# Graph attention, then top-two routed expert feed-forward layers with final normalisation

A Trainium2 kernel in raw Bass, and a series of changes to it. Each change is traced through the code, then its result is given.

The kernel takes G graphs of 512 tokens, runs graph attention with normalisation on each, and scatters every token's row into HBM bins of its two chosen experts. A second phase walks NT = 8G + 15 tiles of 128 bin rows. For each tile the TensorEngine transposes and multiplies, the ScalarEngine copies and applies ReLU, the VectorEngine applies bias, gate weight and residual, and GpSimd scatters the rows to `results`. Once a graph's rows are complete, the sync engine loads them into a slot of `yy`, the TensorEngine sums the two expert rows into `bank[6]` or `bank[7]`, and the VectorEngine normalises them into `x_sb`, from which they are stored. Each engine has its own instruction stream, and explicit semaphore counts per tile, graph or buffer slot order all of them.

## The inputs

The reference program's inputs, by name, type and shape:

~~~text
x: float32 [16, 512, 128]
adj: int32 [16, 512, 512]
L0_gnn_W: float32 [128, 128]
L0_gnn_a_1: float32 [128, 1]
L0_gnn_a_2: float32 [128, 1]
L0_gnn_a_12: float32 [128, 128]
L0_gnn_W_1: float32 [128, 128]
L0_gnn_W_2: float32 [128, 128]
L0_ffn_gate_w: float32 [128, 16]
L0_ffn_gate_b: float32 [16]
L0_ffn_w1: float32 [16, 128, 256]
L0_ffn_b1: float32 [16, 256]
L0_ffn_w2: float32 [16, 256, 128]
L0_ffn_b2: float32 [16, 128]
L0_ffn_gamma: float32 [128]
L0_ffn_beta: float32 [128]
~~~

## The kernel

This version passes the check below. Parts that the changes do not touch are left out, as marked.

~~~python
from contextlib import ExitStack
import concourse.bass as bass
from concourse import mybir
F32 = mybir.dt.float32
BF16 = mybir.dt.bfloat16
I32 = mybir.dt.int32
U32 = mybir.dt.uint32
ALU = mybir.AluOpType
ACT = mybir.ActivationFunctionType
AX_X = mybir.AxisListType.X
P = 128
ALPHA = 0.2
NEG_INF = -9e15
EPS = 1e-5
FAR = 1 << 20
def graph_attention_and_routed_experts(nc, x, adj, W, a_1, a_2, a_12, W_1, W_2, gate_w, gate_b, w1, b1, w2, b2,
                                       gamma, beta, out):
    G, N, D = x.shape
    TPG = N // P
    TILES = G * TPG
    TOK = G * N
    E, _, F = w1.shape
    FC = F // P
    K = 2
    assert D == P and N == 512 and FC == 2 and E == 16
    META = 2
    ROW = D + META
    BIN = TOK + P
    PAD_ROW = E * BIN
    TU = 16
    XS = 16
    WS = 12
    NB = 6
    WF = 8
    XT = TOK * K // P + E
    NT = XT - 1
    XC = 2
    SEG = G * E
    XP = XT // XC
    assert XT % TU == 0
    TURNS = XT // TU
    YB = 6
    VB = 4
    RB = 4
    bins = nc.dram_tensor("expert_bins", (PAD_ROW + P, ROW), F32, kind="Internal").ap()
    results = nc.dram_tensor("expert_results", (TOK * K, D), F32, kind="Internal").ap()
    with ExitStack() as ctx:
        def sb(name, shape, dt=F32):
            return ctx.enter_context(nc.sbuf_tensor(name, shape, dt))
        def sem(name):
            return ctx.enter_context(nc.semaphore(name))
        bank = [ctx.enter_context(nc.psum_tensor(f"bank{i}", [P, 512], F32)) for i in range(8)]
        ident = sb("ident", [P, P])
        ident_bf = sb("ident_bf", [P, P], BF16)
# ... lines 55 to 66 left out
        WT = sb("WT", [P, D])
# ... lines 68 to 89 left out
        with ExitStack() as graph_only:
            adj_sb = graph_only.enter_context(nc.sbuf_tensor("adj_sb", [P, TPG, N], I32))
            no_edge = graph_only.enter_context(nc.sbuf_tensor("no_edge", [P, TPG, N], BF16))
            relu4 = graph_only.enter_context(nc.sbuf_tensor("relu4", [P, 2, N], F32))
            prob = graph_only.enter_context(nc.sbuf_tensor("prob", [P, TPG, N], F32))
# ... lines 95 to 123 left out
        PADC = 8
# ... lines 125 to 133 left out
        diag = sb("diag", [P, 2, XT])
        first_row_i = sb("first_row_i", [P, XT], I32)
        expert_i = sb("expert_i", [P, XT], I32)
        segment_i = sb("segment_i", [P, XT], I32)
        xg = sb("xg", [P, XS, ROW])
        xgT = sb("xgT", [P, NB, P])
        w1_cur = sb("w1_cur", [P, WS, F])
        hidT = sb("hidT", [P, NB, F])
        y = sb("y", [P, XS, D])
        final_mv = sb("final_mv", [P, VB, TPG, 2])
        final_var = sb("final_var", [P, VB, TPG])
        final_rstd = sb("final_rstd", [P, VB, TPG])
        final_root = sb("final_root", [P, VB, TPG])
        final_half = sb("final_half", [P, VB, TPG])
        s_early, s_gnn_w, s_late, s_const = sem("early_made"), sem("gnn_weights_loaded"), sem("late_loaded"), sem("constants_made")
        s_first_w, s_gate_w = sem("first_weights_loaded"), sem("gate_weights_loaded")
        s_M, s_u1, s_W21 = sem("query_weights_made"), sem("query_bias_steps"), sem("product_weights_centred")
        s_b1, s_b1_cols = sem("b1_transposed"), sem("b1_cols_copied")
        s_wt, s_wt_sb = sem("setup_matmul_done"), sem("setup_copied")
        s_x, s_adj = [sem(f"x_loaded_{u}") for u in range(3)], sem("adj_loaded")
        s_mask = sem("mask_made")
        s_bn, s_bn1, s_bn2 = sem("first_stats_made"), sem("feat_stats_made"), sem("row_stats_made")
        s_mv1, s_mv2 = sem("feat_variances_made"), sem("row_variances_made")
        s_rs1, s_rs2 = sem("feat_rstd_made"), sem("row_rstd_made")
        s_row_out, s_row_kept, s_slots = sem("row_out_copied"), sem("row_kept"), sem("slot_steps")
        s_pow = [sem("feat_rstd_step"), sem("row_rstd_step")]
# ... lines 160 to 174 left out
        s_padrow = sem("pad_tile_written")
        s_xg = [sem(f"tokens_loaded_{u}") for u in range(XS)]
        s_tx, s_xgt = sem("xgT_done"), sem("xgT_copied")
        s_mm1, s_hr = sem("hidden_done"), sem("hidden_relu_made")
        s_w1 = [sem(f"expert_w1_loaded_{u}") for u in range(WS)]
        s_mm2, s_y = sem("expert_out_done"), sem("expert_out_made")
        s_sc = [sem(f"results_scattered_{u}") for u in range(XS)]
        s_gap, s_gexp, s_biased = sem("gap_made"), sem("gate_exp_made"), sem("bias_added")
        s_yy = [sem(f"results_loaded_{u}") for u in range(YB)]
        s_fvar = sem("final_var_made")
        s_sum, s_fs, s_beta = sem("tokens_summed"), sem("final_stats"), sem("beta_added")
        s_centred, s_fmv, s_frs, s_fo = sem("final_centred"), sem("final_mean_var"), sem("final_rstd"), sem("final_made")
        s_root, s_newton = sem("final_root_made"), sem("final_rstd_steps")
        s_out = sem("out_stored")
        s_settled = {name: sem(f"waited_{name}") for name in ("Pool", "DVE")}
        def wait_for(eng, s, value):
            if not isinstance(value, int) or value > 0:
                eng.wait_ge(s, value)
        def settle(eng):
            eng.sem_inc(s_settled[eng.engine.name], 1)
        def tiles_of(array, k):
            return array[:, k * TPG:(k + 1) * TPG] if isinstance(k, int) else array[:, bass.ds(k * TPG, TPG)]
        def xg_of(k):
            return x_sb[:, k * TPG:(k + 1) * TPG, :] if isinstance(k, int) else x_sb[:, bass.ds(k * TPG, TPG), :]
        res_v = results.rearrange("(g i p k) d -> g p i (k d)", g=G, p=P, k=K)
        def load_results(eng, g):
            eng.dma_start(yy[:, g % YB, :, :], res_v[G - 1 - g]).then_inc(s_yy[g % YB], 16)
        def tile_at(array, k, i):
            t = k * TPG + i
            return array[:, bass.ds(t, 1)] if not isinstance(t, int) else array[:, t:t + 1]
        class Steps:
            def __init__(self, eng, s, turn, each, done=0):
                self.eng, self.s, self.turn, self.each, self.n = eng, s, turn, each, done
            def did(self, ins):
                ins.then_inc(self.s, 1)
                self.n += 1
            def wait(self):
                self.eng.wait_ge(self.s, self.turn * self.each + self.n)
            def end(self):
                assert self.n == self.each, (self.n, self.each)
        def turns(body, after=3):
            for k in range(-2, G + after):
                body(k, k % 2, k // 2)
        def has(k, back):
            return not isinstance(k, int) or 0 <= k - back < G
        named = [0]
        def int_registers(eng, table, at, n, high):
            named[0] += 1
            regs = [eng.alloc_register(f"{table.name}_{named[0]}_{i}") for i in range(n)]
            eng.reg_load(regs, table[0:1, bass.ds(at, n)] if not isinstance(at, int) else table[0:1, at:at + n])
            out = [nc.s_assert_within(eng.snap(r), 0, high, skip_runtime_bounds_check_because="made from counts")
                   for r in regs]
            return out, regs
        class TileNumbers:
            def __init__(self, eng, table, high):
                self.eng, self.table, self.high = eng, table, high
                self.held = {}
            def fetch(self, k):
                if k >= TURNS or k in self.held:
                    return
                old = self.held.pop(k - 2, None)
                if old is not None:
                    for r in old[1]:
                        self.eng.free_register(r)
                self.held[k] = int_registers(self.eng, self.table, k * TU, TU, self.high)
            def of(self, t):
                self.fetch(t // TU)
                return self.held[t // TU][0][t % TU]
            def ahead(self, t):
                if t % TU == TU // 2:
                    self.fetch(t // TU + 1)
        LAG = 2
        LOAD_AT, SUM_AT, STATS_AT, CENTRE_AT, ROOT_AT, FINAL_AT, STORE_AT = 38, 41, 38, 39, 44, 43, 53
        def graph_at(t, first):
            return (t - first) // 8 if t >= first and (t - first) % 8 == 0 and (t - first) // 8 < G else None
        def not_finished(t):
            done = (t - E - 7) // 8 + 1 if t >= E + 7 else 0
            return (G - done) * TPG * P * K
        def xT_of(t):
            return bank[t % NB][:, 0:P]
        def hidden_of(t, c):
            return bank[t % NB][:, (1 + c) * P:(2 + c) * P]
        def out_psum(t):
            return bank[t % NB][:, 3 * P:3 * P + D]
        def sums_of(g):
            return bank[NB + g % 2][:, :]
        def free_registers(eng, regs):
            for r in regs:
                eng.free_register(r)
        LATE = 5
        GATE_STEPS, SLOT_STEPS = 3, 3
        def bin_wait(eng, g):
            if g >= 0:
                eng.wait_ge(s_bin[g % RB], 16 * K * TPG * (g // RB + 1))
        def load_expert(eng, e, t):
            eng.dma_start(w1_cur[:, t % WS, :], w1[bass.ds(e, 1)].rearrange("a p f -> p (a f)")).then_inc(s_w1[t % WS], 16)
        block = ctx.enter_context(nc.Block())
        @block.sync
        def _(sp):
            x_v = x.rearrange("g (i p) d -> g p i d", p=P)
            adj_v = adj.rearrange("g (i p) j -> g p i j", p=P)
            def bcast(v, n):
                return v.rearrange("(a n) -> a n", a=1).to_broadcast((P, n))
            def load_x(g):
                sp.dma_start(xg_of(g), x_v[g]).then_inc(s_x[g % 3], 16)
            def load_adj(g):
                wait_for(sp, s_mask, g)
                sp.dma_start(adj_sb[:, :, :], adj_v[g]).then_inc(s_adj, 16)
# ... lines 283 to 314 left out
            def load_w1(t):
                wait_for(sp, s_mm1, t - WS + 1)
                load_expert(sp, experts.of(t), t)
            starts.fetch(0)
            experts.fetch(0)
            out_v = out.rearrange("g (i p) d -> g p i d", p=P)
            def store(g):
                sp.wait_ge(s_fo, g + 1)
                sp.dma_start(out_v[g], xg_of(g)).then_inc(s_out, 16)
            def load_sums(g):
                wait_for(sp, s_sum, g - YB + 1)
                load_results(sp, g)
            sp.wait_ge(s_pad, 16 * E)
            for g in range(G - RB, G):
                bin_wait(sp, g)
            for t in range(NT):
                row = starts.of(t)
# ... lines 332 to 336 left out
                    load_sums(graph_at(t, LOAD_AT))
                if graph_at(t, STORE_AT) is not None:
                    store(graph_at(t, STORE_AT))
                starts.ahead(t)
                experts.ahead(t)
            loaded = (NT - 1 - LOAD_AT) // 8 + 1
            stored = (NT - 1 - STORE_AT) // 8 + 1
            first = NT - XS
            for g in range(loaded, G):
                for t in range(first, 8 * g + E + 7):
                    sp.wait_ge(s_sc[t % XS], 16 * (t // XS + 1))
                first = 8 * g + E + 7
                load_sums(g)
                store(stored + g - loaded)
            for g in range(stored + G - loaded, G):
                store(g)
            sp.wait_ge(s_out, 16 * G)
        @block.gpsimd
        def _(pool):
            nc.gpsimd.memset(ident[:, :], 0.0)
            nc.gpsimd.memset(before_bf[:, :], 1.0)
            nc.gpsimd.memset(ones_bf[:, :], 1.0)
            nc.gpsimd.memset(ones[:, :], 1.0)
            nc.gpsimd.memset(half[:, :], -0.5)
            nc.gpsimd.memset(pad_rows[:, :], 0.0).then_inc(s_early, 1)
            pool.wait_ge(s_early, 1)
            nc.gpsimd.memset(pad_rows[:, D:D + 1].bitcast(U32), FAR)
            nc.gpsimd.affine_select(ident[:, :], ident[:, :], [[-1, P]], ALU.not_equal, 1.0, base=0,
                                    channel_multiplier=1)
            nc.gpsimd.affine_select(before_bf[:, :], before_bf[:, :], [[1, P]], ALU.is_gt, 0.0, base=0,
                                    channel_multiplier=-1).then_inc(s_early, 1)
            pool.wait_ge(s_early, 2)
            nc.gpsimd.tensor_copy(ident_bf[:, :], ident[:, :])
            nc.gpsimd.iota(expert_no[:, :], [[1, E]], base=0, channel_multiplier=0,
# ... lines 371 to 379 left out
            def rstds(o, n, made, done):
                pool.wait_ge(made, n)
                settle(pool)
                nc.gpsimd.tensor_scalar(var_eps[:, o:o + TPG], mv[:, o:o + TPG, 1:2].rearrange("p a b -> p (a b)"), EPS,
                                        None, ALU.add).then_inc(s_pow[o // TPG], 1)
                pool.wait_ge(s_pow[o // TPG], n)
                if o == 0:
                    wait_for(pool, s_feat, n - 1)
                nc.gpsimd.tensor_tensor(rstd[:, o:o + TPG], var_eps[:, o:o + TPG], half[:, o:o + TPG],
                                        ALU.pow).then_inc(done, 1)
            def scatter_row(g, i, j):
                r = g % RB
                nc.gpsimd.indirect_dma_start(bins, bass.IndirectOffsetOnAxis(ap=slots[:, r, i, j:j + 1], axis=0),
                                             row_out[:, r, j, i, :], None).then_inc(s_bin[r], 16)
            def after_masked(k, i):
                if has(k, 0):
                    pool.wait_ge(s_em, k * TPG + i + 1)
            def after_prob(k, n):
                if has(k, 0):
                    pool.wait_ge(s_exp, k * TPG + n)
            def body(k, b, h):
                if has(k, 4):
                    pool.wait_ge(s_slot, k - 3)
                    pool.wait_ge(s_row_out, k - 3)
                    settle(pool)
                    scatter_row(k - 4, 0, 0)
# ... lines 406 to 419 left out
                    scatter_row(k - 4, 2, 1)
                    after_masked(k, 3)
                    scatter_row(k - 4, 3, 0)
                    after_prob(k, 3)
                    scatter_row(k - 4, 3, 1)
            turns(body, 4)
            def scatter_results(t):
                pool.wait_ge(s_y, t + 1)
                nc.gpsimd.indirect_dma_start(results[0:not_finished(t), :],
                                             bass.IndirectOffsetOnAxis(ap=xg[:, t % XS, D:D + 1].bitcast(U32), axis=0),
                                             y[:, t % XS, :], None, bounds_check=not_finished(t) - 1,
                                             oob_is_err=False).then_inc(s_sc[t % XS], 16)
            for t in range(NT):
                scatter_results(t)
        @block.scalar
        def _(act):
            act.dma_start(W_sb[:, :], W).then_inc(s_first_w, 16)
            act.dma_start(a12_sb[:, :], a_12).then_inc(s_first_w, 16)
            act.preload_act_table(ACT.Exp)
            act.dma_start(W21[:, 0:D], W_2).then_inc(s_gnn_w, 16)
            act.dma_start(W21[:, D:2 * D], W_1).then_inc(s_gnn_w, 16)
            def copied(ins):
                ins.then_inc(s_wt_sb, 1)
            act.wait_ge(s_wt, 1)
            copied(nc.scalar.copy(WT[:, :], bank[0][:, 0:P]))
            copied(nc.scalar.copy(a12T[:, :], bank[0][:, P:2 * P]))
            act.wait_ge(s_wt, 2)
# ... lines 447 to 449 left out
            def pt_copy(g, i):
                n = g * TPG + i
                act.wait_ge(s_pt, n + 1)
                wait_for(act, s_pv, n - 1)
                nc.scalar.copy(probT[:, i % 2, :], bank[2 + i % 2][:, :]).then_inc(s_pto if i % 2 else s_pte, 1)
            def relu(k, i):
                act.wait_ge(s_s, k * TPG + i + 1)
                nc.scalar.activation(relu4[:, i % 2, :], bank[i % 2][:, :], ACT.Relu, scale=4.0).then_inc(s_relu, 1)
            def exps(k, i):
                act.wait_ge(s_em, k * TPG + i + 1)
                nc.scalar.activation(prob[:, i, :], prob[:, i, :], ACT.Exp, bias=row_min[:, i:i + 1], scale=-1.0,
                                     accum_out=tile_at(row_sum, k, i)).then_inc(s_exp, 1)
            def elu_exp(g):
                act.wait_ge(s_z, g + 1)
                nc.scalar.activation(z_exp[:, :, :], z[:, :, :], ACT.Exp).then_inc(s_e, 1)
            def rows_copy(g):
                act.wait_ge(s_x2t, g + 1)
                nc.scalar.copy(x2T[:, :], bank[7][:, :]).then_inc(s_x2t_sb, 1)
            def products_copy(k, b):
                for pair in range(2):
                    act.wait_ge(s_hv, 2 * k + pair + 1)
                    if pair == 0:
                        wait_for(act, s_z, k - 1)
                    nc.scalar.copy(vh[:, b, 2 * pair:2 * pair + 2, :].rearrange("p a b -> p (a b)"),
                                   bank[4 + pair][:, :]).then_inc(s_hv_sb, 1)
            def features_copy(g, b):
                act.wait_ge(s_ft, g + 1)
                nc.scalar.activation(featT[:, b, :], bank[4][:, :], ACT.Identity, bias=ones[:, 0:1]).then_inc(s_ft_sb, 1)
            def queries_copy(g, b):
                act.wait_ge(s_qt, g + 1)
                if g == 0:
                    act.wait_ge(s_u1, 2)
                nc.scalar.activation(qT[:, b, :], bank[5][:, :], ACT.Identity, bias=u1[:, :]).then_inc(s_qt_sb, 1)
            def rows_out(g):
                act.wait_ge(s_x2n, g + 1)
                nc.scalar.copy(row_out[:, g % RB, 1, :, 0:D], row_out[:, g % RB, 0, :, 0:D]).then_inc(s_row_out, 1)
            def features(g):
                act.wait_ge(s_fshift, g + 1)
                wait_for(act, s_ft, g)
                for c in range(TPG):
                    last = nc.scalar.activation(feat[:, c, :], x_sb[:, g * TPG + c, :], ACT.Identity,
                                                bias=feat_shift[:, c:c + 1], scale=rstd[:, c:c + 1])
                last.then_inc(s_feat, 1)
            def gate_exps(g):
                act.wait_ge(s_gap, g + 1)
                wait_for(act, s_slot, g)
                nc.scalar.activation(gate_exp[:, :], gap[:, :], ACT.Exp).then_inc(s_gexp, 1)
# ... lines 497 to 545 left out
            def x_copy(t):
                act.wait_ge(s_tx, t + 1)
                wait_for(act, s_mm1, t - NB + 1)
                nc.scalar.copy(xgT[:, t % NB, :], xT_of(t)).then_inc(s_xgt, 1)
            def hidden_relu(t):
                e = experts.of(t)
                act.wait_ge(s_mm1, t + 1)
                wait_for(act, s_mm2, t - NB + 1)
                for c in range(FC):
                    r = nc.scalar.activation(hidT[:, t % NB, c * P:(c + 1) * P], hidden_of(t, c), ACT.Relu,
                                             bias=b1_cols[:, bass.ds(e * FC + c, 1)])
                r.then_inc(s_hr, 1)
            def final_root_of(g):
                act.wait_ge(s_fvar, g + 1)
                nc.scalar.activation(final_root[:, g % VB, :], final_var[:, g % VB, :], ACT.Sqrt).then_inc(s_root, 1)
            act.preload_act_table(ACT.Sqrt)
            for step in range(NT + LAG):
                if step >= LAG:
                    hidden_relu(step - LAG)
                    experts.ahead(step - LAG)
                if step < NT:
                    x_copy(step)
                if graph_at(step, ROOT_AT) is not None:
                    final_root_of(graph_at(step, ROOT_AT))
            for g in range((NT + LAG - 1 - ROOT_AT) // 8 + 1, G):
                final_root_of(g)
        @block.tensor
        def _(pe):
            mm = nc.tensor.matmul
            pe.wait_ge(s_const, 1)
            pe.wait_ge(s_first_w, 16 * 4)
            nc.tensor.transpose(bank[0][:, 0:P], W_sb[:, :], ident[:, :])
            nc.tensor.transpose(bank[0][:, P:2 * P], a12_sb[:, :], ident[:, :]).then_inc(s_wt, 1)
            pe.wait_ge(s_wt_sb, 2)
            mm(bank[1][:, 0:D], a12T[:, :], WT[:, :], start=True, stop=True)
            mm(bank[1][:, D:D + 1], WT[:, :], a1_sb[:, :], start=True, stop=True)
            mm(bank[1][:, D + 1:D + 2], WT[:, :], a2_sb[:, :], start=True, stop=True).then_inc(s_wt, 1)
            pe.wait_ge(s_wt_sb, 3)
# ... lines 584 to 590 left out
            def prob_transposes(g, i):
                pe.wait_ge(s_exp, g * TPG + i + 1)
                wait_for(pe, s_pto if i % 2 else s_pte, g * 2 + i // 2)
                for c in range(TPG):
                    last = nc.tensor.transpose(bank[2 + i % 2][:, c * P:(c + 1) * P], prob[:, i, c * P:(c + 1) * P],
                                               ident[:, :])
                last.then_inc(s_pt, 1)
            def scores(k, b, i):
                if i == 0:
                    pe.wait_ge(s_mask, k + 1)
                    pe.wait_ge(s_qt_sb, k + 1)
                wait_for(pe, s_em, k * TPG + i - 1)
                mm(bank[i % 2][:, :], ident_bf[:, :], no_edge[:, i, :], start=True, stop=False)
                mm(bank[i % 2][:, :], qT[:, b, i * P:(i + 1) * P], featT[:, b, :], start=False, stop=True).then_inc(s_s, 1)
            def values(g, b, i):
                if i == 0:
                    wait_for(pe, s_z, g)
                    pe.wait_ge(s_hv_sb, 2 * g + 2)
                pe.wait_ge(s_pto if i % 2 else s_pte, g * 2 + i // 2 + 1)
                for c in range(TPG):
                    last = mm(bank[6][:, i * P:(i + 1) * P], probT[:, i % 2, c * P:(c + 1) * P], vh[:, b, c, 0:D],
                              start=(c == 0), stop=(c == TPG - 1))
                last.then_inc(s_pv, 1)
            def ranks(g):
                pe.wait_ge(s_member, g + 1)
                for a in range(TPG + 1):
                    o = bank[7][:, E * (a + 1):E * (a + 2)]
                    for c in range(a):
                        last = mm(o, ones_bf[:, :], member[:, c, :], start=(c == 0), stop=(a == TPG and c == a - 1))
                    if a < TPG:
                        last = mm(o, before_bf[:, :], member[:, a, :], start=(a == 0), stop=True)
                last.then_inc(s_rank, 1)
# ... lines 623 to 632 left out
            def rows_transposes(g):
                pe.wait_ge(s_x2n, g + 1)
                wait_for(pe, s_slot, g)
                for c in range(TPG):
                    last = nc.tensor.transpose(bank[7][:, c * P:(c + 1) * P], row_out[:, g % RB, 0, c, 0:D], ident[:, :])
                last.then_inc(s_x2t, 1)
            def logits(g):
                pe.wait_ge(s_x2t_sb, g + 1)
                if g == 0:
                    pe.wait_ge(s_gate_w, 16 * 2)
                for c in range(TPG):
                    last = mm(bank[7][:, E * (c + 1):E * (c + 2)], x2T[:, c * P:(c + 1) * P], gate_sb[:, :],
                              start=True, stop=True)
                last.then_inc(s_logit, 1)
            def features_transposes(g):
                pe.wait_ge(s_feat, g + 1)
                wait_for(pe, s_hv_sb, 2 * g - 1)
                for i in range(TPG):
                    last = nc.tensor.transpose(bank[4][:, i * P:(i + 1) * P], feat[:, i, :], ident[:, :])
                last.then_inc(s_ft, 1)
            def queries(g, b):
                pe.wait_ge(s_ft_sb, g + 1)
                wait_for(pe, s_hv_sb, 2 * g)
                mm(bank[5][:, :], M_sb[:, :], featT[:, b, :], start=True, stop=True).then_inc(s_qt, 1)
# ... lines 657 to 688 left out
                    values(k - 1, 1 - b, 2)
                    values(k - 1, 1 - b, 3)
            turns(body)
            pe.wait_ge(s_late, 16 * LATE)
            nc.tensor.transpose(bank[1][:, 0:E * FC], b1_rows[:, :], ident[0:E * FC, 0:E * FC]).then_inc(s_b1, 1)
            pe.wait_ge(s_diag, 1)
            for j in range(2):
                last = mm(bank[0][:, j * XT:(j + 1) * XT], ones[0:XP, :], diag[0:XP, j, :], start=True, stop=True)
            last.then_inc(s_spread, 1)
            pe.wait_ge(s_tab_done, 1)
            pe.wait_ge(s_b1_cols, 1)
            experts = TileNumbers(pe, expert_i, E - 1)
            def x_transpose(t):
                pe.wait_ge(s_xg[t % XS], 16 * (t // XS + 1))
                wait_for(pe, s_y, t - NB + 1)
                nc.tensor.transpose(xT_of(t), xg[:, t % XS, 0:D], ident[:, :]).then_inc(s_tx, 1)
            def first(t):
                pe.wait_ge(s_xgt, t + 1)
                pe.wait_ge(s_w1[t % WS], 16 * (t // WS + 1))
                for c in range(FC):
                    m1 = mm(hidden_of(t, c), w1_cur[:, t % WS, c * P:(c + 1) * P], xgT[:, t % NB, :], start=True, stop=True)
                m1.then_inc(s_mm1, 1)
            def second(t):
                e = experts.of(t)
                pe.wait_ge(s_hr, t + 1)
                for c in range(FC):
                    m2 = mm(out_psum(t), hidT[:, t % NB, c * P:(c + 1) * P],
                            w2_sb[:, bass.ds((e * FC + c) * D, D)], start=(c == 0), stop=(c == FC - 1))
                m2.then_inc(s_mm2, 1)
            def sums(g):
                pe.wait_ge(s_yy[g % YB], 16 * (g // YB + 1))
                wait_for(pe, s_fo, g - 1)
                for j in range(K):
                    last = mm(sums_of(g).rearrange("p (a d) -> p a d", a=TPG), ident[:, :],
                              yy[:, g % YB, :, j * D:(j + 1) * D], start=(j == 0), stop=(j == K - 1))
                last.then_inc(s_sum, 1)
            for step in range(NT + 2 * LAG):
                if 0 <= step - 2 * LAG:
                    second(step - 2 * LAG)
                    experts.ahead(step - 2 * LAG)
                if 0 <= step - LAG < NT:
                    first(step - LAG)
                if step < NT:
                    x_transpose(step)
                if graph_at(step, SUM_AT) is not None:
                    sums(graph_at(step, SUM_AT))
            for g in range((NT + 2 * LAG - 1 - SUM_AT) // 8 + 1, G):
                sums(g)
        @block.vector
        def _(dve):
            V = nc.vector
            def xt(k, i):
                t = k * TPG + i
                return x_sb[:, t, :] if isinstance(t, int) else x_sb[:, bass.ds(t, 1), :].rearrange("p a d -> p (a d)")
            def mask(k):
                dve.wait_ge(s_adj, 16 * (k + 1))
                wait_for(dve, s_s, k * TPG)
                V.tensor_scalar(no_edge[:, :, :], adj_sb[:, :, :], 0.0, NEG_INF, ALU.is_le, ALU.mult).then_inc(s_mask, 1)
            def stats(k, o, s_stats, s_made):
                settle(dve)
                for i in range(TPG):
                    last = V.bn_stats(bn[:, o + i, :], xt(k, i))
                last.then_inc(s_stats, 1)
                dve.wait_ge(s_stats, k + 1)
                settle(dve)
                for i in range(TPG):
                    last = V.bn_aggr(mv[:, o + i, :], bn[:, o + i, :])
                last.then_inc(s_made, 1)
            V.memset(mv[:, :, :], 1.0).then_inc(s_bn, 1)
            dve.wait_ge(s_bn, 1)
            def scores(k, i):
                dve.wait_ge(s_relu, k * TPG + i + 1)
                wait_for(dve, s_pt, (k - 1) * TPG + i + 1)
                settle(dve)
                V.tensor_tensor_reduce(prob[:, i, :], bank[i % 2][:, :], relu4[:, i % 2, :], -ALPHA, 3e38,
                                       ALU.add, ALU.min, row_min[:, i:i + 1]).then_inc(s_em, 1)
            def pt_copy(g, i):
                n = g * TPG + i
                dve.wait_ge(s_pt, n + 1)
                wait_for(dve, s_pv, n - 1)
                V.tensor_copy(probT[:, i % 2, :], bank[2 + i % 2][:, :]).then_inc(s_pto, 1)
            def elu_parts(g, b):
                zs = Steps(dve, s_zs, g, 3)
                dve.wait_ge(s_pv, (g + 1) * TPG)
                zs.did(V.reciprocal(rinv[:, :], tiles_of(row_sum, g)))
                zs.wait()
                for i in range(TPG):
                    last = V.scalar_tensor_tensor(out=z[:, i, :], in0=bank[6][:, i * P:(i + 1) * P],
# ... lines 777 to 779 left out
            def elu_sum(g):
# ... lines 781 to 784 left out
                dve.wait_ge(s_e, g + 1)
                zs.wait()
                zs.did(V.scalar_tensor_tensor(out=xg_of(g), in0=z_exp[:, :, :], scalar=1.0, in1=xg_of(g),
                                              op0=ALU.min, op1=ALU.add))
                zs.wait()
                zs.end()
            def feature_shift(g):
                dve.wait_ge(s_rs1, g + 1)
                wait_for(dve, s_feat, g)
                V.scalar_tensor_tensor(out=feat_shift[:, :], in0=mv[:, 0:TPG, 0:1].rearrange("p a b -> p (a b)"), scalar=-1.0,
                                       in1=rstd[:, 0:TPG], op0=ALU.mult, op1=ALU.mult).then_inc(s_fshift, 1)
            def rows(g):
                dve.wait_ge(s_rs2, g + 1)
                bin_wait(dve, g - RB)
                for i in range(TPG):
                    last = V.tensor_scalar(row_out[:, g % RB, 0, i, 0:D], xt(g, i), mv[:, TPG + i, 0:1],
                                           rstd[:, TPG + i:TPG + i + 1], ALU.subtract, ALU.mult)
                last.then_inc(s_x2n, 1)
            def query_weights():
                dve.wait_ge(s_wt_sb, 5)
                dve.wait_ge(s_wt, 3)
                V.tensor_reduce(M_rows[:, 0:1], bank[2][:, 0:D], AX_X, ALU.add).then_inc(s_M, 1)
                dve.wait_ge(s_M, 1)
                V.tensor_scalar(M_rows[:, 1:2], M_rows[:, 0:1], u2[:, 0:1], -1.0 / D, ALU.subtract, ALU.mult).then_inc(s_M, 1)
                dve.wait_ge(s_M, 2)
                V.tensor_scalar(M_sb[:, :], bank[2][:, 0:D], M_rows[:, 1:2], None, ALU.add).then_inc(s_M, 1)
            def query_bias():
                dve.wait_ge(s_wt, 4)
                V.scalar_tensor_tensor(out=u1[:, :], in0=bank[1][:, 2 * D:2 * D + 1], scalar=-1.0 / D, in1=u1[:, :],
                                       op0=ALU.mult, op1=ALU.add).then_inc(s_u1, 1)
                V.scalar_tensor_tensor(out=W21[:, :], in0=bank[3][:, 0:2 * D], scalar=-1.0 / D, in1=W21[:, :],
                                       op0=ALU.mult, op1=ALU.add).then_inc(s_W21, 1)
                dve.wait_ge(s_wt, 5)
                dve.wait_ge(s_u1, 1)
                V.tensor_tensor(u1[:, :], u1[:, :], bank[0][:, 0:1], ALU.subtract).then_inc(s_u1, 1)
            def first_stats(g):
                dve.wait_ge(s_x[g % 3], 16 * (g // 3 + 1))
                stats(g, 0, s_bn1, s_mv1)
# ... lines 823 to 919 left out
            def add_beta(g):
                V.scalar_tensor_tensor(out=xg_of(g), in0=xg_of(g), scalar=-1.0,
                                       in1=beta_all[:, :].rearrange("p (a d) -> p a d", a=1).to_broadcast((P, TPG, D)),
                                       op0=ALU.add, op1=ALU.add).then_inc(s_beta, 1)
# ... lines 924 to 945 left out
            tb.did(V.tensor_tensor(seg_end[:, 1:].rearrange("p (g e) -> p g e", g=G), grown[:, :, :],
                                   scan[0][:, 0:G, PADC + E - 1:PADC + E].to_broadcast((P, G, E)), ALU.add))
            tb.wait()
            tb.did(V.tensor_tensor(seg_skip[:, :, :], ntile[:, 0:G, :],
                                   seg_end[:, 0:SEG].rearrange("p (g e) -> p g e", g=G), ALU.subtract))
            tb.did(V.tensor_tensor(passed[:, :, :],
                                   seg_end[:, 1:].rearrange("p (a s) -> p a s", a=1).to_broadcast((P, XC, SEG)),
                                   tile_no[:, :].rearrange("p (a s) -> p a s", s=1).to_broadcast((P, XC, SEG)), ALU.is_le))
            tb.wait()
            tb.did(V.scalar_tensor_tensor(out=seg_row[:, 0:SEG].rearrange("p (g e) -> p g e", g=G), in0=seg_skip[:, :, :],
                                          scalar=float(P), in1=starts_of, op0=ALU.mult, op1=ALU.add))
            tb.did(V.tensor_reduce(col[:, 3, :], passed[:, :, :], AX_X, ALU.add))
            tb.wait()
            tb.did(V.tensor_tensor(row_step[:, :], seg_row[:, 1:], seg_row[:, 0:SEG], ALU.subtract))
            tb.wait()
            tb.did(V.tensor_tensor(passed_rows[:, :, :], passed[:, :, :],
                                   row_step[:, :].rearrange("p (a s) -> p a s", a=1).to_broadcast((P, XC, SEG)), ALU.mult))
            tb.wait()
            tb.did(V.tensor_reduce(col[:, 1, :], passed_rows[:, :, :], AX_X, ALU.add))
            tb.wait()
            tb.did(V.scalar_tensor_tensor(out=col[:, 2, :], in0=tile_no[:, :], scalar=float(P), in1=col[:, 1, :],
                                          op0=ALU.mult, op1=ALU.add))
            tb.wait()
            for j in range(2):
                for c in range(XC):
# ... lines 971 to 975 left out
            V.tensor_scalar(first_row_i[:, :], bank[0][:, 0:XT], float(PAD_ROW), None, ALU.min)
            tb.wait()
            V.tensor_scalar(expert_i[:, :], segment_i[:, :], E - 1, None, ALU.bitwise_and).then_inc(s_tab_done, 1)
            for g in range(G):
                add_beta(g)
            dve.wait_ge(s_tab_done, 1)
            experts = TileNumbers(dve, expert_i, E - 1)
            def out_of(t):
                e, v = experts.of(t), t % XS
                dve.wait_ge(s_mm2, t + 1)
                V.tensor_tensor(out_psum(t), out_psum(t), b2_all[:, bass.ds(e * D, D)], ALU.add).then_inc(s_biased, 1)
                wait_for(dve, s_sc[v], 16 * (t // XS))
                dve.wait_ge(s_biased, t + 1)
                V.scalar_tensor_tensor(out=y[:, v, :], in0=out_psum(t), scalar=xg[:, v, D + 1:D + 2], in1=xg[:, v, 0:D],
                                       op0=ALU.mult, op1=ALU.add).then_inc(s_y, 1)
            def final_stats(g):
                dve.wait_ge(s_sum, g + 1)
                for i in range(TPG):
                    r = V.bn_stats(bn[:, i, :], sums_of(g)[:, i * P:(i + 1) * P])
                r.then_inc(s_fs, 1)
            def final_variance(g):
                dve.wait_ge(s_fs, g + 1)
                for i in range(TPG):
                    r = V.bn_aggr(final_mv[:, g % VB, i, :], bn[:, i, :])
                r.then_inc(s_fmv, 1)
            def variance_eps(g):
                dve.wait_ge(s_fmv, g + 1)
                V.tensor_scalar(final_var[:, g % VB, :], final_mv[:, g % VB, :, 1:2].rearrange("p a b -> p (a b)"), K * K * EPS,
                                None, ALU.add).then_inc(s_fvar, 1)
            def centre(g):
                for i in range(TPG):
                    o = sums_of(g)[:, i * P:(i + 1) * P]
                    r = V.scalar_tensor_tensor(out=o, in0=o, scalar=final_mv[:, g % VB, i, 0:1], in1=gamma_all[:, :],
                                               op0=ALU.subtract, op1=ALU.mult)
                r.then_inc(s_centred, 1)
            def final_sum(g):
                dve.wait_ge(s_frs, g + 1)
                dve.wait_ge(s_centred, g + 1)
                for i in range(TPG):
                    r = V.scalar_tensor_tensor(out=xt(g, i), in0=sums_of(g)[:, i * P:(i + 1) * P],
                                               scalar=final_rstd[:, g % VB, i:i + 1], in1=xt(g, i), op0=ALU.mult, op1=ALU.add)
                r.then_inc(s_fo, 1)
            def final_newton(g):
                n = Steps(dve, s_newton, g, 3)
                v = g % VB
                dve.wait_ge(s_root, g + 1)
                n.did(V.reciprocal(final_rstd[:, v, :], final_root[:, v, :]))
                n.wait()
                n.did(V.scalar_tensor_tensor(out=final_half[:, v, :], in0=final_rstd[:, v, :], scalar=-0.5,
                                             in1=final_rstd[:, v, :], op0=ALU.mult, op1=ALU.mult))
                n.wait()
                n.did(V.tensor_tensor(final_half[:, v, :], final_half[:, v, :], final_var[:, v, :], ALU.mult))
                n.wait()
                V.scalar_tensor_tensor(out=final_rstd[:, v, :], in0=final_half[:, v, :], scalar=1.5,
                                       in1=final_rstd[:, v, :], op0=ALU.add, op1=ALU.mult).then_inc(s_frs, 1)
                n.end()
            dve.wait_ge(s_beta, G)
            for t in range(NT):
                out_of(t)
                experts.ahead(t)
                if graph_at(t, STATS_AT) is not None:
                    final_stats(graph_at(t, STATS_AT))
                    final_variance(graph_at(t, STATS_AT))
                    variance_eps(graph_at(t, STATS_AT))
                if graph_at(t, CENTRE_AT) is not None:
                    centre(graph_at(t, CENTRE_AT))
                if graph_at(t, FINAL_AT) is not None:
                    final_newton(graph_at(t, FINAL_AT))
                    final_sum(graph_at(t, FINAL_AT))
            begun = (NT - 1 - STATS_AT) // 8 + 1
            centred = (NT - 1 - CENTRE_AT) // 8 + 1
            ended = (NT - 1 - FINAL_AT) // 8 + 1
            for g in range(ended, G):
                if g >= begun:
                    final_stats(g)
                    final_variance(g)
                    variance_eps(g)
                if g >= centred:
                    centre(g)
                final_newton(g)
                final_sum(g)
_INS = ["x", "adj", "L0_gnn_W", "L0_gnn_a_1", "L0_gnn_a_2", "L0_gnn_a_12", "L0_gnn_W_1", "L0_gnn_W_2", "L0_ffn_gate_w",
        "L0_ffn_gate_b", "L0_ffn_w1", "L0_ffn_b1", "L0_ffn_w2", "L0_ffn_b2", "L0_ffn_gamma", "L0_ffn_beta"]
def kernel(**inputs):
    import numpy as _np
    import concourse.bacc as _bacc
    from concourse import mybir as _mybir
    from concourse.bass_utils import run_bass_kernel_spmd as _run
    nc = _bacc.Bacc("TRN2", target_bir_lowering=False, num_devices=1)
    arrays, args = {}, []
    for name in _INS:
        a = _np.ascontiguousarray(inputs[name])
        arrays[f"in_{name}_dram"] = a
        args.append(nc.dram_tensor(f"in_{name}_dram", a.shape, _mybir.dt.from_np(a.dtype), kind="ExternalInput").ap())
    out = nc.dram_tensor("out_0_dram", arrays["in_x_dram"].shape, _mybir.dt.float32, kind="ExternalOutput").ap()
    graph_attention_and_routed_experts(nc, *args, out)
    r = _run(nc, [arrays], core_ids=[0])
    return r.results[0]["out_0_dram"]
~~~

## The check

Each version is built for the chip and then run in the instruction-level simulator with its race detector on. The run must end, and the outputs must be finite and agree with the reference within bounds. A version can fail by a data race (a PSUM bank conflict among them), a semaphore race, a deadlock, NaN or inf, wrong values, a read of memory that it has not written, or a refusal by the build. The simulator fills memory that was never written with NaN and refuses most reads of bytes that still belong to an earlier tile.

## Change 1, to the kernel above

~~~diff
--- before.py
+++ after.py
@@ -31,6 +31,7 @@
     XS = 16
     WS = 12
     NB = 6
+    WARM = 72
     WF = 8
     XT = TOK * K // P + E
     NT = XT - 1
@@ -186,6 +187,7 @@
         s_centred, s_fmv, s_frs, s_fo = sem("final_centred"), sem("final_mean_var"), sem("final_rstd"), sem("final_made")
         s_root, s_newton = sem("final_root_made"), sem("final_rstd_steps")
         s_out = sem("out_stored")
+        s_yy_late, s_half_out = sem("late_results_loaded"), sem("last_half_made")
         s_settled = {name: sem(f"waited_{name}") for name in ("Pool", "DVE")}
         def wait_for(eng, s, value):
             if not isinstance(value, int) or value > 0:
@@ -346,11 +348,20 @@
                 for t in range(first, 8 * g + E + 7):
                     sp.wait_ge(s_sc[t % XS], 16 * (t // XS + 1))
                 first = 8 * g + E + 7
-                load_sums(g)
-                store(stored + g - loaded)
-            for g in range(stored + G - loaded, G):
+                if g < G - 1:
+                    load_sums(g)
+                    store(stored + g - loaded)
+            b = (G - 1) % YB
+            wait_for(sp, s_sum, G - YB)
+            sp.dma_start(yy[:, b, 0:2, :], res_v[0][:, 0:2, :]).then_inc(s_yy[b], 16)
+            sp.dma_start(yy[:, b, 2:4, :], res_v[0][:, 2:4, :]).then_inc(s_yy_late, 16)
+            for g in range(stored + G - 1 - loaded, G - 1):
                 store(g)
-            sp.wait_ge(s_out, 16 * G)
+            for h in range(2):
+                sp.wait_ge(s_half_out, h + 1)
+                sp.dma_start(out_v[G - 1][:, 2 * h:2 * h + 2, :],
+                             xg_of(G - 1)[:, 2 * h:2 * h + 2, :]).then_inc(s_out, 16)
+            sp.wait_ge(s_out, 16 * (G + 1))
         @block.gpsimd
         def _(pool):
             nc.gpsimd.memset(ident[:, :], 0.0)
@@ -698,6 +709,10 @@
             pe.wait_ge(s_tab_done, 1)
             pe.wait_ge(s_b1_cols, 1)
             experts = TileNumbers(pe, expert_i, E - 1)
+            experts.fetch(0)
+            bin_wait(pe, G - 2)
+            for n in range(WARM):
+                nc.tensor.transpose(bank[NB - 1][:, 0:P], ident[:, :], ident[:, :])
             def x_transpose(t):
                 pe.wait_ge(s_xg[t % XS], 16 * (t // XS + 1))
                 wait_for(pe, s_y, t - NB + 1)
@@ -732,7 +747,7 @@
                     x_transpose(step)
                 if graph_at(step, SUM_AT) is not None:
                     sums(graph_at(step, SUM_AT))
-            for g in range((NT + 2 * LAG - 1 - SUM_AT) // 8 + 1, G):
+            for g in range((NT + 2 * LAG - 1 - SUM_AT) // 8 + 1, G - 1):
                 sums(g)
         @block.vector
         def _(dve):
@@ -1042,10 +1057,35 @@
                 if graph_at(t, FINAL_AT) is not None:
                     final_newton(graph_at(t, FINAL_AT))
                     final_sum(graph_at(t, FINAL_AT))
+            def last_stats():
+                g = G - 1
+                b = g % YB
+                dve.wait_ge(s_fo, g)
+                for h in range(2):
+                    if h == 0:
+                        dve.wait_ge(s_yy[b], 16 * (g // YB + 1))
+                    else:
+                        dve.wait_ge(s_yy_late, 16)
+                    V.tensor_tensor(sums_of(g)[:, 2 * h * P:(2 * h + 2) * P].rearrange("p (a d) -> p a d", a=2),
+                                    yy[:, b, 2 * h:2 * h + 2, 0:D], yy[:, b, 2 * h:2 * h + 2, D:2 * D],
+                                    ALU.add).then_inc(s_sum, 1)
+                    dve.wait_ge(s_sum, g + 1 + h)
+                    for i in range(2 * h, 2 * h + 2):
+                        r = V.bn_stats(bn[:, i, :], sums_of(g)[:, i * P:(i + 1) * P])
+                r.then_inc(s_fs, 1)
+            def last_sum():
+                g = G - 1
+                dve.wait_ge(s_frs, g + 1)
+                dve.wait_ge(s_centred, g + 1)
+                for i in range(TPG):
+                    r = V.scalar_tensor_tensor(out=xt(g, i), in0=sums_of(g)[:, i * P:(i + 1) * P],
+                                               scalar=final_rstd[:, g % VB, i:i + 1], in1=xt(g, i), op0=ALU.mult, op1=ALU.add)
+                    if i % 2:
+                        r.then_inc(s_half_out, 1)
             begun = (NT - 1 - STATS_AT) // 8 + 1
             centred = (NT - 1 - CENTRE_AT) // 8 + 1
             ended = (NT - 1 - FINAL_AT) // 8 + 1
-            for g in range(ended, G):
+            for g in range(ended, G - 1):
                 if g >= begun:
                     final_stats(g)
                     final_variance(g)
@@ -1054,6 +1094,12 @@
                     centre(g)
                 final_newton(g)
                 final_sum(g)
+            last_stats()
+            final_variance(G - 1)
+            variance_eps(G - 1)
+            centre(G - 1)
+            final_newton(G - 1)
+            last_sum()
 _INS = ["x", "adj", "L0_gnn_W", "L0_gnn_a_1", "L0_gnn_a_2", "L0_gnn_a_12", "L0_gnn_W_1", "L0_gnn_W_2", "L0_ffn_gate_w",
         "L0_ffn_gate_b", "L0_ffn_w1", "L0_ffn_b1", "L0_ffn_w2", "L0_ffn_b2", "L0_ffn_gamma", "L0_ffn_beta"]
 def kernel(**inputs):
~~~

The change adds `WARM` transposes before the expert tiles and gives the last graph its own path, with split loads, a VectorEngine sum and split stores. Two things are to be checked: whether `s_sum`, `s_yy_late` and `s_half_out` order every access to the last graph's `yy`, `sums_of` and `x_sb`, and whether `bank[NB - 1]` has no pending reader when the transposes write it.

With `NT` = 8G + 15, `loaded` is G - 2, and the closing `s_sc` waits cover every tile before the split loads. These wait for `s_sum` at G - 6, so slot b's former graph, G - 7, has been summed. `last_stats` waits for `s_fo` at G - 1. By then the TensorEngine's G - 1 increments of `s_sum` are in, and graph G - 3 has left the bank. Half 0 waits for `s_yy[b]`, half 1 for `s_yy_late`. The two adds raise `s_sum` to G and G + 1, each awaited before `bn_stats`. `last_sum` raises `s_half_out` after columns 1 and 3, and each half store waits for its count. Stores number G - 1 plus 2, matching `16 * (G + 1)`.

`bank[5]` was read by `queries_copy` and `products_copy`. The TensorEngine waited for `s_qt_sb` in `scores` and `s_hv_sb` in `values` before leaving the graph phase. Matmuls complete in program order, as the Trainium skill's page "TensorE: Matmul & The Clock Gate" states, so `x_transpose(5)` overwrites the `WARM` output before raising `s_tx` to 6 for `x_copy(5)`.

Verdict: it passes the check.

Result: the version passed the check.

## Change 2, on top of change 1

~~~diff
--- before.py
+++ after.py
@@ -709,10 +709,6 @@
             pe.wait_ge(s_tab_done, 1)
             pe.wait_ge(s_b1_cols, 1)
             experts = TileNumbers(pe, expert_i, E - 1)
-            experts.fetch(0)
-            bin_wait(pe, G - 2)
-            for n in range(WARM):
-                nc.tensor.transpose(bank[NB - 1][:, 0:P], ident[:, :], ident[:, :])
             def x_transpose(t):
                 pe.wait_ge(s_xg[t % XS], 16 * (t // XS + 1))
                 wait_for(pe, s_y, t - NB + 1)
~~~

The change removes the early `experts.fetch(0)`, the `bin_wait(pe, G - 2)` and the `WARM` transposes from the TensorEngine's stream. Two things are to be checked: whether `experts.of` in `second` loads its registers from a finished `expert_i`, and whether the first `x_transpose` calls are ordered after the earlier users of their banks by the waits that remain.

The VectorEngine writes `expert_i` in the instruction that carries `.then_inc(s_tab_done, 1)`. `pe.wait_ge(s_tab_done, 1)` still stands above `experts = TileNumbers(pe, expert_i, E - 1)`. `second(0)`, at step 4, calls `experts.of(0)`, which runs `fetch(0)` and loads 16 registers there. `experts.ahead` fetches turn 1 at tile 8 as it did. Every register load thus follows the finished table.

`x_transpose(0)` to `x_transpose(5)` write banks 0 to 5. The VectorEngine reads `bank[0]` for `first_row_i` before the instruction that raises `s_tab_done`, and `s_b1_cols` covers `bank[1]`. Banks 2 and 3 are read by `pt_copy`, whose `s_pte` and `s_pto` counts `values` waits for. Banks 4 and 5 are covered by `s_ft_sb` in `queries`, `s_qt_sb` in `scores` and `s_hv_sb` in `values`.

The removed transposes read only `ident` and raised no semaphore, so `s_tx` still counts tiles alone. The removed `bin_wait` guarded no bin read on this engine: the sync engine runs `bin_wait(sp, g)` for the last four graphs before its tile loop, and `x_transpose` still waits for `s_xg`.

Verdict: it passes the check.

Result: the version passed the check.

## Change 3, on top of change 1

~~~diff
--- before.py
+++ after.py
@@ -31,7 +31,7 @@
     XS = 16
     WS = 12
     NB = 6
-    WARM = 72
+    WARM = 40
     WF = 8
     XT = TOK * K // P + E
     NT = XT - 1
~~~

The change lowers `WARM`, the number of transposes issued into `bank[NB - 1]` before the expert tiles, from 72 to 40. Two things are to be checked: whether what follows on the TensorEngine is ordered by semaphores at any number of these transposes, and whether `x_copy` reads `bank[NB - 1]` only after `x_transpose(NB - 1)` has overwritten it.

`nc.tensor.transpose(bank[NB - 1][:, 0:P], ident[:, :], ident[:, :])` carries no `then_inc`, so 40 of them leave every semaphore where 72 did. After them, `x_transpose(t)` waits for `s_xg`, `first(t)` for `s_xgt` and `s_w1`, `second(t)` for `s_hr` and `sums(g)` for `s_yy`. Each value is computed from a tile or graph number, and none contains `WARM`. In front of them stand the `s_tab_done` wait for `experts.fetch(0)` and `bin_wait(pe, G - 2)`, both unchanged. The order therefore holds at any count of these transposes.

`bank[5]` has no graph-phase reader left: `queries_copy` and `products_copy` were awaited through `s_qt_sb` and `s_hv_sb`. `xT_of(5)` is the same 128 columns that the transposes write. `x_copy(5)` waits for `s_tx` at 6, and `x_transpose(5)` gives the sixth increment. The Trainium skill, on its page "TensorE: Matmul & The Clock Gate", says matmuls start and complete in program order, so all 40 writes are finished and overwritten by then. `first(5)` opens its columns with `start=True`, so no earlier value is accumulated.

Verdict: it passes the check.

Result: the version passed the check.

## Change 4, on top of change 1

~~~diff
--- before.py
+++ after.py
@@ -747,7 +747,7 @@
                     x_transpose(step)
                 if graph_at(step, SUM_AT) is not None:
                     sums(graph_at(step, SUM_AT))
-            for g in range((NT + 2 * LAG - 1 - SUM_AT) // 8 + 1, G - 1):
+            for g in range((NT + 2 * LAG - 1 - SUM_AT) // 8 + 1, G):
                 sums(g)
         @block.vector
         def _(dve):
~~~

The change extends the TensorEngine's closing loop of `sums(g)` calls from `G - 1` to `G`, so that it includes the last graph. Two things are to be checked: whether `sums(G - 1)` reads `yy[:, b, 2:4, :]` only after its load has landed, and whether `sums_of(G - 1)` and the `s_sum` counts awaited in `last_stats` are each produced in a fixed order.

The sync engine fills slot b = (G - 1) % YB with two loads. The load of `yy[:, b, 0:2, :]` adds 16 to `s_yy[b]`, and the load of `yy[:, b, 2:4, :]` adds 16 to `s_yy_late`. `sums(G - 1)` waits for `s_yy[g % YB]` at `16 * (g // YB + 1)`, which the first load alone completes, and for `s_fo` at G - 2. Its matmul then reads `yy[:, g % YB, :, j * D:(j + 1) * D]`, all four columns. The TensorEngine never waits for `s_yy_late`, so columns 2 and 3 may still be arriving and may hold the slot's former graph. This read races with the second load.

A second fault lies in the bank and the counts. `sums(G - 1)` and the adds in `last_stats` both write `sums_of(G - 1)` and both increment `s_sum`, with no order between them, so the value G does not name one producer.

The read is met first. The VectorEngine's first add also waits for `s_yy[b]`, and it needs `s_fo` at G - 1, one graph more than the matmul needs. The kernel has a data race on `yy`.

Verdict: it fails with a data race.

Result: the version failed with a data race.

~~~text
RaceCondition: Single-core race (core 0)
READ(yy) without proper synchronization with prior op WRITE(yy) that updates late_results_loaded to 16, but this READ only waited on late_results_loaded >= 0. The prior op is SDMA packets on HWDGE queue of SP (qSPDynamicHW) engines 0,1,2,3,4,5,6,7,8,9,10,11,12,13,14,15 (#357 on engine 0).
Prior Instruction I-2485 :  SP DMACopy out=[dt.float32@yy_set+3584:[[6144, 128], [256, 2], [1, 256]]] in=[dt.float32@expert_results_set+65536:[[256, 128], [32768, 2], [1, 256]]] queue=qSPDynamicHW mode=Copy oob_is_err=True cce_op=AluOpType.bypass single_packet=False ant_dge_precooked=True  update:S[late_results_loaded]+=16
[cut]
~~~

## Change 5, on top of change 3

~~~diff
--- before.py
+++ after.py
@@ -710,7 +710,8 @@
             pe.wait_ge(s_b1_cols, 1)
             experts = TileNumbers(pe, expert_i, E - 1)
             experts.fetch(0)
-            bin_wait(pe, G - 2)
+            r = (G - 1) % RB
+            pe.wait_ge(s_bin[r], 16 * K * TPG * ((G - 1) // RB) + 16 * 3)
             for n in range(WARM):
                 nc.tensor.transpose(bank[NB - 1][:, 0:P], ident[:, :], ident[:, :])
             def x_transpose(t):
~~~

The change replaces `bin_wait(pe, G - 2)` ahead of the `WARM` transposes with a wait on `s_bin[(G - 1) % RB]` for three scatters' increments beyond the earlier graphs' total. Two things are to be checked: whether the awaited value of `s_bin[r]` corresponds to a determined set of finished scatters, and whether `bank[NB - 1]` has no pending reader when the transposes begin.

Each `scatter_row` ends in `.then_inc(s_bin[r], 16)`, and a graph has `K * TPG` = 8 of them, 128 in all. The new wait asks for the earlier graphs' total on slot r plus 48. Graph G - 1 is scattered at k = G + 3, where `has(k, 0)` is false, so `after_masked` and `after_prob` wait for nothing, and the scatters can be in flight together on one semaphore. The Trainium skill's page "DMA: Bandwidth & Descriptors" says that the 16 engines each post their own +1 and that a later DMA's early completions fill an earlier one's count. Thus 48 may be three whole scatters, or six engines' posts from each of eight. The value names no fixed set of finished scatters, and the wait is a semaphore race.

`bank[5]` is free at that point: `queries_copy` and `products_copy` were awaited through `s_qt_sb` and `s_hv_sb`.

The transposes behind the wait read only `ident`, and the sync engine takes the full `bin_wait(sp, g)` before its tile loop. A chip's results would not be harmed, but the check refuses the ambiguous count.

Verdict: it fails with a semaphore race.

Result: the version failed with a semaphore race.

~~~text
SemaphoreRace: PE (I-9365) waits for semaphore $160 rows_in_bins_3 >= 432, which can be met by Pool (I-3173) (incremented it to 400), Pool (I-3176) (incremented it to 416), Pool (I-3179) (incremented it to 432) and also by Pool (I-3188) (incremented it to 480), Pool (I-3191) (incremented it to 496), Pool (I-3194) (incremented it to 512): on hardware the wait may pass after either.
~~~
